# A change to a kernel

A Trainium2 kernel in Tile for eight cores. Each change is traced through the code before it is run; then its result is given, and at the end why.

## The inputs

From the reference program:

~~~python
kernel_name = 'mk_sandwich_d1_jaxref_r4_64e541'
~~~

The reference program's inputs, by name, type and shape, before any split over the cores:

~~~text
L0_attn_x: bfloat16 [2, 2048, 256]
L0_attn_Wq: bfloat16 [256, 256]
L0_attn_Wk: bfloat16 [256, 256]
L0_attn_Wv: bfloat16 [256, 256]
L0_attn_Wo: bfloat16 [256, 256]
L0_attn_q_norm_w: bfloat16 [16]
L0_attn_k_norm_w: bfloat16 [16]
L0_ffn_w1_w: bfloat16 [1024, 256]
L0_ffn_w1_s: bfloat16 [1024]
L0_ffn_w2_w: bfloat16 [1024, 256]
L0_ffn_w2_s: bfloat16 [1024]
L0_ffn_h1_w: bfloat16 [1024, 1024]
L0_ffn_h1_s: bfloat16 [1024]
L0_ffn_h2_w: bfloat16 [1024, 1024]
L0_ffn_h2_s: bfloat16 [1024]
L0_ffn_w3_w: bfloat16 [256, 1024]
L0_ffn_w3_s: bfloat16 [256]
~~~

## The kernel

This version passes the check below.

~~~python
import functools
import numpy as np
import ml_dtypes
import concourse.bass as bass
import concourse.tile as tile
from concourse import mybir
from concourse.libnrt import (
    TRN2_NUM_CORES_PER_NODE,
    PhysicalAddress,
    get_dma_mask_from_physical,
    logical_to_physical_core_id,
)
from concourse.kernels.custom_comms.subchip_allgather import CoreProgram, Write, plan as quad_plan
ACT = mybir.ActivationFunctionType
ALU = mybir.AluOpType
F32 = mybir.dt.float32
BF16 = mybir.dt.bfloat16
T, D, H, HD = 2048, 256, 16, 16
NCH = 4
HID = 1024
ALL8 = ("core_a", "core_b", "hbm")
GROUPS = [list(range(8))]
def input_shard_spec():
    return {
        "L0_attn_x": ("core_a", None, None),
        "L0_ffn_w1_w": (ALL8, None),
        "L0_ffn_w1_s": (ALL8,),
        "L0_ffn_w2_w": (ALL8, None),
        "L0_ffn_w2_s": (ALL8,),
        "L0_ffn_h1_w": (ALL8, None),
        "L0_ffn_h1_s": (ALL8,),
        "L0_ffn_h2_w": (ALL8, None),
        "L0_ffn_h2_s": (ALL8,),
        "L0_ffn_w3_w": (None, ALL8),
    }
@functools.cache
def chip_plan():
    node = TRN2_NUM_CORES_PER_NODE
    phys = [logical_to_physical_core_id(lg, 0, trn_type="TRN2") for lg in range(node)]
    progs = {}
    for lg, ps in enumerate(phys):
        first = lg - lg % 8
        masks = [(pd, get_dma_mask_from_physical(ps, pd)) for pd in phys[first : first + 8]]
        taken, writes = 0, {}
        for pd, mask in sorted(masks, key=lambda m: bin(m[1]).count("1")):
            mine = [e for e in range(16) if (mask & ~taken) >> e & 1][:2]
            assert len(mine) == 2
            engines = sum(1 << e for e in mine)
            taken |= engines
            writes[pd] = Write(pd, engines)
        progs[ps] = CoreProgram(ps, lg % 8, tuple(writes[pd] for pd, _ in masks))
    return tuple(progs[ph] for ph in range(node))
def _tables():
    inv = 1.0 / 10000.0 ** (np.arange(0, HD, 2, dtype=np.float32) / HD)
    fr = np.outer(np.arange(T, dtype=np.float32), inv).astype(np.float32)
    c, s = np.cos(fr), np.sin(fr)
    cos = np.concatenate([c, c], 1)
    sin = np.concatenate([-s, s], 1)
    cs = np.stack([cos, sin], 1)
    cs = cs.reshape(4, 4, 4, 32, 2, HD).transpose(2, 1, 3, 0, 4, 5)
    cs = cs.reshape(4, 128, NCH * 2 * HD)
    key = np.arange(128)[None, None, :]
    q = np.arange(32)[None, :, None] + 32 * np.arange(4)[:, None, None]
    m = np.where(key > q, -30000.0, 0.0)
    m = np.tile(m[:, None], (1, 4, 1, 1)).reshape(4, 128, 128)
    ident = np.eye(128)
    rep = np.tile(np.eye(32)[None, :, None, :], (4, 1, 4, 1)).reshape(128, 128)
    per_core = np.concatenate([cs, m], 2)
    return (
        per_core.astype(np.float32).astype(ml_dtypes.bfloat16),
        np.concatenate([ident, rep], 1).astype(ml_dtypes.bfloat16),
    )
def kernel(tc, ins, outs):
    nc = tc.nc
    x = ins["L0_attn_x"]
    out = outs[0]
    pc_np, id_np = _tables()
    pc_dram = nc.inline_tensor(pc_np, name="per_core_tables")
    id_dram = nc.inline_tensor(id_np, name="ident_tables")
    ET = mybir.EngineType
    pid = nc.sync.partition_id()
    r = nc.sync.snap(pid % 4)
    with tc.sbuf_pool(name="const", bufs=1) as const, tc.sbuf_pool(name="work", bufs=2) as work:
        xt = const.tile([128, NCH, D], BF16, name="xt")
        xv = x[0, :, :].rearrange("(j i r t) d -> r j i t d", j=4, i=4, r=4, t=32)
        tabs = const.tile([128, 128 + 128], BF16, name="tabs")
        idt = const.tile([128, 256], BF16, name="idt")
        for j in range(NCH):
            nc.sync.dma_start(
                out=xt[:, j, :],
                in_=xv[bass.ds(r, 1), j].rearrange("a i t d -> (a i) t d"),
            )
        nc.sync.dma_start(out=tabs[:], in_=pc_dram[bass.ds(r, 1), :, :].rearrange("a p f -> (a p) f"))
        nc.scalar.dma_start(out=idt[:], in_=id_dram[:, :])
        wqkv = const.tile([128, 2, 768], BF16, name="wqkv")
        for n, w in enumerate(("Wq", "Wk", "Wv")):
            nc.scalar.dma_start(
                out=wqkv[:, :, n * 256 : (n + 1) * 256],
                in_=ins["L0_attn_" + w][:, :].rearrange("(k p) o -> p k o", p=128),
            )
        nw = const.tile([128, 2, HD], BF16, name="nw")
        for n, w in enumerate(("q", "k")):
            nc.gpsimd.dma_start(
                out=nw[:, n, :], in_=ins[f"L0_attn_{w}_norm_w"][:].partition_broadcast(128)
            )
        wo = const.tile([128, 2, 256], BF16, name="wo")
        nc.scalar.dma_start(out=wo[:], in_=ins["L0_attn_Wo"][:, :].rearrange("(k p) o -> p k o", p=128))
        wn = const.tile([128, 2816], BF16, name="wn")
        sc = const.tile([128, 6], BF16, name="sc")
        nc.sync.dma_start(out=wn[:, 0:256], in_=ins["L0_ffn_w1_w"][:, :])
        nc.sync.dma_start(out=wn[:, 256:512], in_=ins["L0_ffn_w2_w"][:, :])
        nc.sync.dma_start(out=wn[:, 512:1536], in_=ins["L0_ffn_h1_w"][:, :])
        nc.sync.dma_start(out=wn[:, 1536:2560], in_=ins["L0_ffn_h2_w"][:, :])
        nc.sync.dma_start(
            out=wn[:, 2560:2816].rearrange("p (k o) -> p k o", k=2),
            in_=ins["L0_ffn_w3_w"][:, :].rearrange("(k p) o -> p k o", p=128),
        )
        for n, s in enumerate(("w1", "w2", "h1", "h2")):
            nc.gpsimd.dma_start(out=sc[:, n : n + 1], in_=ins[f"L0_ffn_{s}_s"][:].unsqueeze(1))
        nc.gpsimd.dma_start(out=sc[:, 4:6], in_=ins["L0_ffn_w3_s"][:].rearrange("(k p) -> p k", p=128))
        ident = idt[:, 0:128]
        irep = idt[:, 128:256].rearrange("p (g t) -> p g t", g=4)
        cs = tabs[:, 0:128].rearrange("p (j c d) -> p j c d", j=4, c=2)
        mk = tabs[:, 128:256]
        kr = [const.tile([128, 4, 4, 128], BF16, name=f"kr{j}") for j in range(NCH)]
        kt = [const.tile([128, 4, 4, 4, 32], BF16, name=f"kt{j}") for j in range(NCH)]
        vt = [const.tile([128, 4, H * 17], BF16, name=f"vt{j}") for j in range(NCH)]
        qt = const.tile([128, NCH, 4, 128], BF16, name="qt")
        snd = [const.tile([128, 512 + H * 17], BF16, name=f"snd{j}") for j in range(NCH)]
        qk = [const.tile([128, 2, H, 32], BF16, name=f"qk{j}") for j in range(NCH)]
        rope = const.tile([128, NCH, 2, 2, HD], BF16, name="rope")
        nws = const.tile([128, 2, HD], BF16, name="nws")
        wall = const.tile([128, 8, 2816], BF16, name="wall")
        wsnd = const.tile([128, 2816], BF16, name="wsnd")
        x1 = const.tile([128, NCH, D], F32, name="x1")
        ao = const.tile([128, NCH, D], BF16, name="ao")
        yo = const.tile([128, NCH, D], BF16, name="yo")
        eps6 = const.tile([128, 1], F32, name="eps6")
        eps5 = const.tile([128, 1], F32, name="eps5")
        nc.vector.memset(eps6[:], 1e-6)
        nc.vector.memset(eps5[:], 1e-5)
        nc.vector.tensor_copy(nws[:, :, 0:8], nw[:, :, 8:16])
        nc.vector.tensor_copy(nws[:, :, 8:16], nw[:, :, 0:8])
        for j in range(NCH):
            for n in range(2):
                nc.vector.tensor_mul(rope[:, j, 0, n, :], cs[:, j, 0, :], nw[:, n, :])
                nc.vector.tensor_mul(rope[:, j, 1, n, :], cs[:, j, 1, :], nws[:, n, :])
        for j in range(NCH):
            nc.gpsimd.memset(qk[j][:], 0.0)
            nc.gpsimd.memset(qk[j][:, 1, :, 16:17], 1.0)
            nc.gpsimd.memset(snd[j][:, 512:].rearrange("p (h e) -> p h e", e=17)[:, :, 16:17], 1.0)
        nc.scalar.preload_act_table_set("natural_log_exp_and_others")
        def rstd_of(dst, var, eps, scale=1.0):
            nc.scalar.activation(dst, var, ACT.Ln, bias=eps[:], scale=scale)
            nc.scalar.activation(dst, dst, ACT.Exp, scale=-0.5)
        def layernorm(dst, src, tag):
            st = work.tile([128, 6], F32, name=f"st_{tag}")
            mv = work.tile([128, 2], F32, name=f"mv_{tag}")
            rs = work.tile([128, 1], F32, name=f"rs_{tag}")
            nc.vector.bn_stats(st[:], src)
            nc.vector.bn_aggr(mv[:], st[:])
            rstd_of(rs[:], mv[:, 1:2], eps5)
            nc.vector.tensor_scalar(dst, src, mv[:, 0:1], rs[:], ALU.subtract, ALU.mult)
        with tc.psum_pool(name="ps0", bufs=2) as ps:
            for j in range(NCH):
                xn = work.tile([128, D], BF16, name="xn")
                layernorm(xn[:], xt[:, j, :], "x")
                tp = ps.tile([128, 2, 128], BF16, name="tp")
                for k in range(2):
                    nc.tensor.transpose(tp[:, k, :], xn[:, k * 128 : (k + 1) * 128], ident)
                xnt = work.tile([128, 2, 128], BF16, name="xnt")
                nc.vector.tensor_copy(xnt[:], tp[:])
                uqk = ps.tile([128, 2, H, HD], F32, name="uqk")
                uv = ps.tile([128, H, HD], F32, name="uv")
                for k in range(2):
                    nc.tensor.matmul(uqk[:], xnt[:, k, :], wqkv[:, k, 0:512], start=k == 0, stop=k == 1)
                for k in range(2):
                    nc.tensor.matmul(uv[:], xnt[:, k, :], wqkv[:, k, 512:768], start=k == 0, stop=k == 1)
                nc.vector.tensor_copy(
                    snd[j][:, 512:].rearrange("p (h e) -> p h e", e=17)[:, :, 0:16], uv[:]
                )
                sq = work.tile([128, 2 * H, HD], BF16, name="sq")
                nc.scalar.activation(sq[:], uqk[:].rearrange("p n h d -> p (n h) d"), ACT.Square)
                ss = work.tile([128, 2 * H], F32, name="ss")
                nc.vector.tensor_reduce(ss[:], sq[:], mybir.AxisListType.X, ALU.add)
                rs = work.tile([128, 2 * H], F32, name="rsqk")
                rstd_of(rs[:], ss[:], eps6, scale=1.0 / HD)
                un = work.tile([128, 2, H, HD], BF16, name="un")
                nc.vector.tensor_tensor(
                    un[:].rearrange("p n h d -> p (n h) d"),
                    uqk[:].rearrange("p n h d -> p (n h) d"),
                    rs[:].unsqueeze(2).to_broadcast([128, 2 * H, HD]),
                    ALU.mult,
                )
                t1 = work.tile([128, 2, H, HD], BF16, name="t1")
                t2 = work.tile([128, 2, H, HD], BF16, name="t2")
                for n in range(2):
                    nc.vector.tensor_mul(
                        t1[:, n], un[:, n], rope[:, j, 0, n, :].unsqueeze(1).to_broadcast([128, H, HD])
                    )
                    for hf in range(2):
                        o = slice(hf * 8, hf * 8 + 8)
                        i = slice(8 - hf * 8, 16 - hf * 8)
                        nc.vector.tensor_mul(
                            t2[:, n, :, o],
                            un[:, n, :, i],
                            rope[:, j, 1, n, o].unsqueeze(1).to_broadcast([128, H, 8]),
                        )
                    nc.vector.tensor_add(qk[j][:, n, :, 0:16], t1[:, n], t2[:, n])
                tq = ps.tile([128, 2, 4, 128], BF16, name="tq")
                for n in range(2):
                    for g in range(4):
                        nc.tensor.transpose(
                            tq[:, n, g, :],
                            qk[j][:, n, 4 * g : 4 * g + 4, :].rearrange("p h d -> p (h d)"),
                            ident,
                        )
                nc.vector.tensor_copy(qt[:, j], tq[:, 0])
                nc.vector.tensor_copy(snd[j][:, 0:512], tq[:, 1].rearrange("p g t -> p (g t)"))
            for n, (a, b) in enumerate(((0, 256), (256, 512), (512, 1536), (1536, 2560), (2560, 2688), (2688, 2816))):
                nc.vector.tensor_scalar(
                    wn[:, a:b], wn[:, a:b], sc[:, n : n + 1], 0.5 if n == 1 else 1.0, ALU.mult, ALU.mult
                )
            for b in range(0, 22, 8):
                m = min(8, 22 - b)
                tw = ps.tile([128, 8, 128], BF16, name="tq")
                for q in range(m):
                    nc.tensor.transpose(tw[:, q, :], wn[:, (b + q) * 128 : (b + q + 1) * 128], ident)
                nc.scalar.copy(wsnd[:, b * 128 : (b + m) * 128], tw[:, 0:m, :].rearrange("p a b -> p (a b)"))
        qp = quad_plan(4, 0)
        with tc.collective(replica_groups=GROUPS, shared_outs=[a[:] for a in kr + vt], sems=NCH, stream="kv") as cc:
            for arm in tc.SwitchCoreId([ET.Pool], n=128):
                me = qp[arm.pa.phys]
                o = me.rank
                for j in range(NCH):
                    trs = []
                    for w in me.writes:
                        pa = PhysicalAddress.from_phys(w.dst)
                        dst = lambda ap: bass.Dst(ap, rid=pa.rid, pnc=pa.pnc, write_sem=cc.sems[j].sem)
                        pieces = [([snd[j][:, 0:512]], [dst(kr[j][:, o, :, :].rearrange("p g t -> p (g t)"))])]
                        for i in range(4):
                            pieces.append(
                                (
                                    [snd[j][32 * i : 32 * i + 32, 512:]],
                                    [dst(vt[j][32 * o : 32 * o + 32, i, :])],
                                )
                            )
                        trs.append(bass.RemoteDMATransfer(dma_engine_mask=w.engines, pieces=pieces))
                    cc.remote_dma_fused(trs)
            for j in range(NCH):
                cc.wait_inc(cc.sems[j], 16, acquire=[kr[j][:], vt[j][:]])
        with tc.collective(replica_groups=GROUPS, shared_outs=[wall[:]], sems=1, stream="w") as cc:
            inc = cc.remote_dma_broadcast_einops(
                wall[:], wsnd[:], remote_sem=cc.sems[0], repeat="R p f -> S p R f"
            )
            cc.wait_inc(cc.sems[0], inc, acquire=[wall[:]])
        every = const.tile([128, 2, NCH, 4, D], BF16, name="every")
        xp = chip_plan()
        def gather(chunks, stream):
            with tc.collective(replica_groups=GROUPS, shared_outs=[every[:]], sems=1, stream=stream) as cc:
                for arm in tc.SwitchCoreId([ET.Pool], n=128):
                    me = xp[arm.pa.phys]
                    b, o = me.rank // 4, me.rank % 4
                    trs = []
                    for w in me.writes:
                        pa = PhysicalAddress.from_phys(w.dst)
                        pieces = [
                            (
                                [yo[32 * i : 32 * i + 32, j, :]],
                                [
                                    bass.Dst(
                                        every[32 * o : 32 * o + 32, b, j, i, :],
                                        rid=pa.rid,
                                        pnc=pa.pnc,
                                        write_sem=cc.sems[0].sem,
                                    )
                                ],
                            )
                            for j in chunks
                            for i in range(4)
                        ]
                        trs.append(bass.RemoteDMATransfer(dma_engine_mask=w.engines, pieces=pieces))
                    cc.remote_dma_fused(trs)
                cc.wait_inc(cc.sems[0], 16, acquire=[every[:]])
            for b in range(2):
                for j in chunks:
                    (nc.sync, nc.scalar)[b].dma_start(
                        out=out[b, :, :].rearrange("(j i p) d -> j p i d", j=4, i=4)[j], in_=every[:, b, j]
                    )
        I32 = mybir.dt.int32
        def ln_dve(dst, src, tag):
            st = work.tile([128, 6], F32, name=f"st_{tag}")
            mv = work.tile([128, 2], F32, name=f"mv_{tag}")
            nc.vector.bn_stats(st[:], src)
            nc.vector.bn_aggr(mv[:], st[:])
            v = work.tile([128, 1], F32, name=f"v_{tag}")
            y = work.tile([128, 1], F32, name=f"y_{tag}")
            a = work.tile([128, 1], F32, name=f"a_{tag}")
            nc.vector.tensor_scalar_add(v[:], mv[:, 1:2], 1e-5)
            nc.vector.tensor_scalar(
                y[:].bitcast(I32), v[:].bitcast(I32), -0.5, 1597463007.0, ALU.mult, ALU.add
            )
            for _ in range(3):
                nc.vector.tensor_scalar(a[:], y[:], y[:], v[:], ALU.mult, ALU.mult)
                nc.vector.tensor_scalar(a[:], a[:], -0.5, 1.5, ALU.mult, ALU.add)
                nc.vector.tensor_mul(y[:], y[:], a[:])
            nc.vector.tensor_scalar(dst, src, mv[:, 0:1], y[:], ALU.subtract, ALU.mult)
        with (
            tc.psum_pool(name="ps_s", bufs=2) as pss,
            tc.psum_pool(name="ps_o", bufs=1) as pso,
            tc.psum_pool(name="ps_f", bufs=2) as psf,
            tc.psum_pool(name="ps_m", bufs=1) as psm,
            tc.sbuf_pool(name="pt", bufs=3) as ptp,
            tc.sbuf_pool(name="ffn", bufs=2) as fp,
            tc.manual_schedule(engines={ET.PE, ET.Activation}),
        ):
            acts = {}
            def scores(j, kb, u, pt):
                kj, ki = kb // 4, kb % 4
                lo = 32 * ki if kj == j else 0
                nq = 128 - lo
                s_ps = pss.tile([128, 2, 512], F32, name="s_ps")
                for g in range(4):
                    for b in range(2):
                        rows = slice(64 * u + 32 * b, 64 * u + 32 * b + 32)
                        nc.tensor.matmul(
                            s_ps[:, b, g * nq : (g + 1) * nq],
                            kt[kj][rows, g, ki, :, :].rearrange("p o t -> p (o t)"),
                            qt[rows, j, g, lo:128],
                            start=g == 0,
                            stop=kj != j and g == 3,
                        )
                if kj == j:
                    for b in range(2):
                        rows = slice(64 * u + 32 * b, 64 * u + 32 * b + 32)
                        nc.tensor.matmul(
                            s_ps[:, b, 0 : 4 * nq].rearrange("p (g q) -> p g q", g=4)[:, :, 0:32],
                            mk[rows, :],
                            irep[rows],
                            start=False,
                            stop=True,
                        )
                nc.scalar.activation(
                    pt[:, 2 * u : 2 * u + 2, :, lo:128],
                    s_ps[:, :, 0 : 4 * nq].rearrange("p b (g q) -> p b g q", g=4),
                    ACT.Exp,
                    scale=0.25,
                )
            def values(j, kb, pt, o_ps):
                kj, ki = kb // 4, kb % 4
                last = kb == 4 * j + 3
                for hh in range(4):
                    for g in range(4):
                        h = 4 * g + hh
                        nc.tensor.matmul(
                            o_ps[:, h, :],
                            pt[:, hh, g, :],
                            vt[kj][:, ki, h * 17 : h * 17 + 17],
                            start=kb == 0 and h == 0,
                            stop=last and h == 15,
                        )
                if last:
                    rl = work.tile([128, H], F32, name="rl")
                    nc.vector.reciprocal(rl[:], o_ps[:, :, 16])
                    nc.vector.tensor_tensor(
                        ao[:, j, :].rearrange("p (h d) -> p h d", d=HD),
                        o_ps[:, :, 0:16],
                        rl[:].unsqueeze(2).to_broadcast([128, H, HD]),
                        ALU.mult,
                    )
            def transposed(src, name):
                tp = psm.tile([128, 2, 128], BF16, name="m")
                for k in range(2):
                    nc.tensor.transpose(tp[:, k, :], src[:, k * 128 : (k + 1) * 128], ident)
                dst = work.tile([128, 2, 128], BF16, name=name)
                nc.vector.tensor_copy(dst[:], tp[:])
                return dst
            def project(j):
                aot = transposed(ao[:, j, :], "aot")
                yield
                wo_ps = psm.tile([128, D], F32, name="m")
                for k in range(2):
                    nc.tensor.matmul(wo_ps[:], aot[:, k, :], wo[:, k, :], start=k == 0, stop=k == 1)
                yl = work.tile([128, D], F32, name="yl")
                ln_dve(yl[:], wo_ps[:], "wo")
                nc.vector.tensor_add(x1[:, j, :], yl[:], xt[:, j, :])
                xn = work.tile([128, D], BF16, name="xn2")
                ln_dve(xn[:], x1[:, j, :], "x1")
                yield
                yield
                acts["x", j] = transposed(xn[:], "xnt2")
                yield
            def glu(j):
                xnt = acts["x", j]
                a1 = fp.tile([128, 8, 128], BF16, name="a1")
                for hf in range(2):
                    pp = []
                    for n in range(2):
                        p = psf.tile([128, 4, 128], F32, name="f")
                        for o in range(4):
                            for k in range(2):
                                nc.tensor.matmul(
                                    p[:, o, :],
                                    wall[:, 4 * hf + o, n * 256 + k * 128 : n * 256 + k * 128 + 128],
                                    xnt[:, k, :],
                                    start=k == 0,
                                    stop=k == 1,
                                )
                        if n == 0:
                            th = fp.tile([128, 4, 128], F32, name="th")
                            nc.scalar.activation(th[:], p[:], ACT.Tanh, scale=0.5)
                            sl = fp.tile([128, 4, 128], F32, name="sl")
                            nc.vector.scalar_tensor_tensor(sl[:], th[:], 1.0, p[:], ALU.add, ALU.mult)
                        else:
                            nc.vector.tensor_mul(a1[:, 4 * hf : 4 * hf + 4, :], sl[:], p[:])
                        yield
                acts["a1", j] = a1
            def hidden(j, layer, direct=False):
                src = acts[f"a{layer + 1}", j]
                if direct:
                    dst = fp.tile([128, 8, 128], BF16, name=f"a{layer + 2}")
                else:
                    pre = fp.tile([128, 8, 128], F32, name="pre")
                for hf in range(2):
                    p = psf.tile([128, 4, 128], F32, name="f")
                    for o in range(4):
                        for k in range(8):
                            base = 512 + 1024 * layer + k * 128
                            nc.tensor.matmul(
                                p[:, o, :],
                                wall[:, 4 * hf + o, base : base + 128],
                                src[:, k, :],
                                start=k == 0,
                                stop=k == 7,
                            )
                        if o < 3:
                            yield
                    if direct:
                        nc.scalar.activation(dst[:, 4 * hf : 4 * hf + 4, :], p[:], ACT.Gelu)
                    else:
                        nc.vector.tensor_copy(pre[:, 4 * hf : 4 * hf + 4, :], p[:])
                    yield
                if direct:
                    acts[f"a{layer + 2}", j] = dst
                else:
                    acts["pre", j] = pre
            def gelu(j, layer):
                dst = fp.tile([128, 8, 128], BF16, name=f"a{layer + 2}")
                nc.scalar.activation(dst[:], acts["pre", j][:], ACT.Gelu)
                acts[f"a{layer + 2}", j] = dst
            def down(j):
                a3 = acts["a3", j]
                f_ps = psm.tile([128, D], F32, name="m")
                for k in range(8):
                    nc.tensor.matmul(f_ps[:], a3[:, k, :], wall[:, k, 2560:2816], start=k == 0, stop=k == 7)
                    if k == 3:
                        yield
                yl = work.tile([128, D], F32, name="yl2")
                ln_dve(yl[:], f_ps[:], "f")
                nc.vector.tensor_add(yo[:, j, :], yl[:], x1[:, j, :])
                yield
            def window(*what):
                for j, layer in what:
                    gelu(j, layer)
                yield
            def chain(*gens):
                for g in gens:
                    yield from g
            def attend(j, filler, pieces):
                nb = 4 * (j + 1)
                o_ps = pso.tile([128, H, 17], F32, name="o_ps")
                pts = {}
                done = 0
                for kb in range(nb + 1):
                    if kb < nb:
                        pt = pts[kb] = ptp.tile([128, 4, 4, 128], BF16, name="pt")
                        lo = 32 * (kb % 4) if kb // 4 == j else 0
                        if lo:
                            nc.gpsimd.memset(pt[:, :, :, 0:lo], 0.0)
                        scores(j, kb, 0, pt)
                        scores(j, kb, 1, pt)
                    if kb > 0:
                        values(j, kb - 1, pts.pop(kb - 1), o_ps)
                    want = pieces * (kb + 1) // (nb + 1)
                    while done < want:
                        if next(filler, "end") == "end":
                            break
                        done += 1
            def rest(filler):
                for _ in filler:
                    pass
            for j in range(NCH):
                for g in range(4):
                    (nc.vector if j < 2 else nc.gpsimd).tensor_copy(
                        kt[j][:, g].rearrange("p i o t -> p o i t"),
                        kr[j][:, :, g, :].rearrange("p o (i t) -> p o i t", i=4),
                    )
            attend(0, iter(()), 0)
            f = chain(project(0), glu(0), hidden(0, 0), window((0, 0)))
            attend(1, f, 17)
            rest(f)
            f = chain(project(1), hidden(0, 1), glu(1), hidden(1, 0), window((0, 1), (1, 0)))
            attend(2, f, 25)
            rest(f)
            f = chain(
                project(2), down(0), hidden(1, 1), glu(2), hidden(2, 0), window((1, 1), (2, 0)), down(1)
            )
            attend(3, f, 29)
            rest(f)
            p3, h2 = project(3), hidden(2, 1)
            for _ in p3:
                for _ in range(2):
                    next(h2, None)
            rest(h2)
            rest(glu(3))
            gelu(2, 1)
            rest(chain(hidden(3, 0, True), down(2), hidden(3, 1, True), down(3)))
        gather((0, 1, 2), "o1")
        gather((3,), "o2")
~~~

## The check

Each version is built for the chip and then run in the instruction-level simulator with its race detector on. The run must end, and the outputs must be finite and agree with the reference within bounds. A version can fail by a data race, a semaphore race, a deadlock, NaN or inf, wrong values, a read of memory that it has not written, or a refusal by the build. The simulator fills memory that was never written with NaN and refuses most reads of bytes that still belong to an earlier tile. Tile gives a tile its slot at its first write; tiles of one tag take their slots in the order in which the code first writes them, while other ready work may be reordered; a deadlock over slots is found when the kernel is built.

## Change 1, to the kernel above

~~~diff
--- before.py
+++ after.py
@@ -254,10 +254,10 @@
                 wall[:], wsnd[:], remote_sem=cc.sems[0], repeat="R p f -> S p R f"
             )
             cc.wait_inc(cc.sems[0], inc, acquire=[wall[:]])
-        every = const.tile([128, 2, NCH, 4, D], BF16, name="every")
+        every = [const.tile([128, 2, 4, D], BF16, name=f"every{j}") for j in range(NCH)]
         xp = chip_plan()
         def gather(chunks, stream):
-            with tc.collective(replica_groups=GROUPS, shared_outs=[every[:]], sems=1, stream=stream) as cc:
+            with tc.collective(replica_groups=GROUPS, shared_outs=[every[j][:] for j in chunks], sems=1, stream=stream) as cc:
                 for arm in tc.SwitchCoreId([ET.Pool], n=128):
                     me = xp[arm.pa.phys]
                     b, o = me.rank // 4, me.rank % 4
@@ -269,7 +269,7 @@
                                 [yo[32 * i : 32 * i + 32, j, :]],
                                 [
                                     bass.Dst(
-                                        every[32 * o : 32 * o + 32, b, j, i, :],
+                                        every[j][32 * o : 32 * o + 32, b, i, :],
                                         rid=pa.rid,
                                         pnc=pa.pnc,
                                         write_sem=cc.sems[0].sem,
@@ -281,11 +281,11 @@
                         ]
                         trs.append(bass.RemoteDMATransfer(dma_engine_mask=w.engines, pieces=pieces))
                     cc.remote_dma_fused(trs)
-                cc.wait_inc(cc.sems[0], 16, acquire=[every[:]])
+                cc.wait_inc(cc.sems[0], 16, acquire=[every[j][:] for j in chunks])
             for b in range(2):
                 for j in chunks:
                     (nc.sync, nc.scalar)[b].dma_start(
-                        out=out[b, :, :].rearrange("(j i p) d -> j p i d", j=4, i=4)[j], in_=every[:, b, j]
+                        out=out[b, :, :].rearrange("(j i p) d -> j p i d", j=4, i=4)[j], in_=every[j][:, b]
                     )
         I32 = mybir.dt.int32
         def ln_dve(dst, src, tag):
@@ -293,17 +293,18 @@
             mv = work.tile([128, 2], F32, name=f"mv_{tag}")
             nc.vector.bn_stats(st[:], src)
             nc.vector.bn_aggr(mv[:], st[:])
+            c = 0.703952253
+            sv = 1.0 / (0.5 * c**3) ** 2
             v = work.tile([128, 1], F32, name=f"v_{tag}")
             y = work.tile([128, 1], F32, name=f"y_{tag}")
             a = work.tile([128, 1], F32, name=f"a_{tag}")
-            nc.vector.tensor_scalar_add(v[:], mv[:, 1:2], 1e-5)
+            nc.vector.tensor_scalar(v[:], mv[:, 1:2], sv, sv * 1e-5, ALU.mult, ALU.add)
             nc.vector.tensor_scalar(
-                y[:].bitcast(I32), v[:].bitcast(I32), -0.5, 1597463007.0, ALU.mult, ALU.add
+                y[:].bitcast(I32), v[:].bitcast(I32), -0.5, float(0x5F1FFFF9), ALU.mult, ALU.add
             )
-            for _ in range(3):
-                nc.vector.tensor_scalar(a[:], y[:], y[:], v[:], ALU.mult, ALU.mult)
-                nc.vector.tensor_scalar(a[:], a[:], -0.5, 1.5, ALU.mult, ALU.add)
-                nc.vector.tensor_mul(y[:], y[:], a[:])
+            for k in (2.38924456, 3.0 / c**2):
+                nc.vector.scalar_tensor_tensor(a[:], y[:], v[:], y[:], ALU.mult, ALU.mult)
+                nc.vector.scalar_tensor_tensor(y[:], a[:], k, y[:], ALU.subtract, ALU.mult)
             nc.vector.tensor_scalar(dst, src, mv[:, 0:1], y[:], ALU.subtract, ALU.mult)
         with (
             tc.psum_pool(name="ps_s", bufs=2) as pss,
@@ -466,26 +467,35 @@
             def chain(*gens):
                 for g in gens:
                     yield from g
-            def attend(j, filler, pieces):
+            blocks = [(j, kb) for j in range(NCH) for kb in range(4 * (j + 1))]
+            o_tiles = {}
+            def block_values(n, pts):
+                j, kb = blocks[n]
+                if kb == 0:
+                    o_tiles[j] = pso.tile([128, H, 17], F32, name="o_ps")
+                values(j, kb, pts.pop(n), o_tiles[j])
+            def attend(j, filler, pieces, aux, pts):
                 nb = 4 * (j + 1)
-                o_ps = pso.tile([128, H, 17], F32, name="o_ps")
-                pts = {}
                 done = 0
-                for kb in range(nb + 1):
-                    if kb < nb:
-                        pt = pts[kb] = ptp.tile([128, 4, 4, 128], BF16, name="pt")
-                        lo = 32 * (kb % 4) if kb // 4 == j else 0
-                        if lo:
-                            nc.gpsimd.memset(pt[:, :, :, 0:lo], 0.0)
-                        scores(j, kb, 0, pt)
-                        scores(j, kb, 1, pt)
-                    if kb > 0:
-                        values(j, kb - 1, pts.pop(kb - 1), o_ps)
-                    want = pieces * (kb + 1) // (nb + 1)
-                    while done < want:
-                        if next(filler, "end") == "end":
-                            break
+                for kb in range(nb):
+                    n = blocks.index((j, kb))
+                    pt = pts[n] = ptp.tile([128, 4, 4, 128], BF16, name="pt")
+                    lo = 32 * (kb % 4) if kb // 4 == j else 0
+                    if lo:
+                        nc.gpsimd.memset(pt[:, :, :, 0:lo], 0.0)
+                    scores(j, kb, 0, pt)
+                    scores(j, kb, 1, pt)
+                    if n > 0:
+                        block_values(n - 1, pts)
+                    if kb:
+                        next(aux, None)
+                    want = pieces * (kb + 1) // nb
+                    while done < want and next(filler, "end") != "end":
                         done += 1
+            def wait_for(gen, steps):
+                for _ in range(steps):
+                    yield
+                rest(gen)
             def rest(filler):
                 for _ in filler:
                     pass
@@ -495,19 +505,23 @@
                         kt[j][:, g].rearrange("p i o t -> p o i t"),
                         kr[j][:, :, g, :].rearrange("p o (i t) -> p o i t", i=4),
                     )
-            attend(0, iter(()), 0)
-            f = chain(project(0), glu(0), hidden(0, 0), window((0, 0)))
-            attend(1, f, 17)
-            rest(f)
-            f = chain(project(1), hidden(0, 1), glu(1), hidden(1, 0), window((0, 1), (1, 0)))
-            attend(2, f, 25)
-            rest(f)
-            f = chain(
-                project(2), down(0), hidden(1, 1), glu(2), hidden(2, 0), window((1, 1), (2, 0)), down(1)
-            )
-            attend(3, f, 29)
-            rest(f)
+            pts = {}
+            attend(0, iter(()), 0, iter(()), pts)
+            p = project(0)
+            f = chain(wait_for(p, 4), glu(0), hidden(0, 0))
+            attend(1, f, 16, p, pts)
+            rest(chain(f, window((0, 0))))
+            p = project(1)
+            f = chain(hidden(0, 1), glu(1), hidden(1, 0))
+            attend(2, f, 20, p, pts)
+            rest(chain(f, window((0, 1), (1, 0))))
+            p = project(2)
+            f = chain(down(0), hidden(1, 1), glu(2), hidden(2, 0))
+            attend(3, f, 22, p, pts)
+            rest(chain(f, window((1, 1), (2, 0))))
+            block_values(len(blocks) - 1, pts)
             p3, h2 = project(3), hidden(2, 1)
+            rest(down(1))
             for _ in p3:
                 for _ in range(2):
                     next(h2, None)
~~~

### Trace

**Step 1. Hunks in order.**
- Hunk 1: `every` becomes four tiles `every0` to `every3` of `[128, 2, 4, D]`. `shared_outs`, the `bass.Dst` index, the `acquire` list and the output DMA source follow.
- Hunk 2: `ln_dve` gets constants `c` and `sv`, a new seed constant, and two `scalar_tensor_tensor` rounds in place of three rounds of three instructions. Tiles `v`, `y`, `a` keep their shapes.
- Hunk 3: `attend` loses its trailing trip. Values run one block late across chunk borders through `blocks`, `o_tiles`, `block_values` and a shared `pts`. A second generator `aux` is advanced inside the loop. `wait_for` is new.
- Hunk 4: the driver passes `project(j)` as `aux`, moves `window` and `down(1)`, and changes piece counts to 16, 20 and 22. PSUM tags touched: `s_ps` (bufs 2), `o_ps` (bufs 1), `f` (bufs 2), `m` (bufs 1).

**Step 2. Gather tiles.** Bytes per partition were 2·4·4·256·2 = 16384. They are now four tiles of 2·4·256·2 = 4096, so the total is unchanged. For chunk j the destination `every[j][32 * o : 32 * o + 32, b, i, :]` is 32 partitions by 256 elements, matching `yo[32 * i : 32 * i + 32, j, :]`. The read `every[j][:, b]` is `[128, 4, D]`, matching `p i d` on the DRAM side. Senders b = 0, 1 and o = 0 to 3 cover every row of each tile before `wait_inc(..., 16, acquire=[every[j][:] for j in chunks])`. The second collective touches only `every[3]`, which the first neither writes nor reads. Nothing is left unwritten here.

**Step 3. Arithmetic of `ln_dve`.** Does the missing factor c, and the flipped sign, come out right? c² = 0.49555, c³ = 0.34884, 0.5·c³ = 0.17442, and sv is about 32.87. With v = sv·(var + 1e-5):
- Round 1 gives y1' = (v·y0² − 2.38924456)·y0, which is −y1/c for y1 = c·y0·(2.38924456 − v·y0²).
- Round 2 has a = v·y1²/c², and y2 = (a − 3/c²)·(−y1/c) = y1·(3 − v·y1²)/c³.
- That is a Newton step 0.5·y1·(3 − v·y1²) divided by 0.5·c³, so y2 = rsqrt(v)/0.17442 = rsqrt(var + 1e-5).

The sign is restored by the second round. The integer seed loses low bits because the Trainium skill's VectorE page says integer operands are exact only below 2^24. A rounding of about 128 in the bit pattern is a relative error near 1e-5 in a seed already off by percents. With a first-round error below about 1e-3, the second round leaves about 1e-6. Values hold.

Legality: `scalar_tensor_tensor(a[:], y[:], v[:], y[:], ...)` has SBUF inputs all starting at partition 0, so quadrants agree. The operand order matches `scalar_tensor_tensor(sl[:], th[:], 1.0, p[:], ...)`. Writing `y` over its own one-column input is elementwise.

**Step 4. Block pipelining.** `blocks` has 4 + 8 + 12 + 16 = 40 entries. Chunk 1 starts at n = 4, chunk 2 at 12, chunk 3 at 24.
- n = 0: scores only.
- n = 4 (j = 1, kb = 0): scores(1, 0), then `block_values(3, pts)` closes chunk 0 and writes `ao[:, 0, :]`.
- n = 5: `block_values(4)` makes a new `o_ps`. Its slot is released by the reciprocal and multiply of chunk 0, which only need matmuls already issued.
- n = 39: scores, values 38; afterwards `block_values(len(blocks) - 1, pts)` does 39 before `project(3)`.

At most two `pt` tiles are live against bufs 3. `if kb: next(aux, None)` starts the projection at kb = 1, after `ao` of the previous chunk was written at kb = 0. Order is sound.

**Step 5. attend(1), fillers.** Pieces: 4 (wait) + 4 (`glu`) + 8 (`hidden`) = 16 over nb = 8, so 2 per trip. kb = 0 and 1 consume the four empty yields, with one `aux` step at kb = 1. kb = 2 takes the second `aux` step, then the filler's fifth call runs `rest(gen)`, which drains `project(0)` and sets `acts["x", 0]` before `glu(0)`. After trip 7, `rest(chain(f, window((0, 0))))` resumes `hidden`, sets `acts["pre", 0]`, then runs `gelu`. Only `project` uses tag `m` here, and each of its `m` tiles is finished within one step: `transposed` ends with its copy, and `wo_ps` is read by `ln_dve` before the next yield.

**Step 6. attend(2), fillers.** want = 20·(kb + 1)//12 gives 1, 3, 5, 6, 8, 10. `glu(1)` begins at piece 9, at kb = 5. The fourth `aux` step, which sets `acts["x", 1]`, is at kb = 4. No missing key. The fillers `hidden` and `glu` use `psf` tag `f`, so `m` is again held only by `project(1)`.

**Step 7. attend(3), fillers, tag `m`.** The filler now begins with `down(0)`, which also takes `m`, and `down` has a yield inside its accumulation: `if k == 3: yield`. Can `project(2)` ask for `m` in that gap?
- kb = 0 (n = 24): scores, `block_values(23)`, no `aux`. want = 22·1//16 = 1. One call of the filler: `f_ps = psm.tile([128, D], F32, name="m")`, matmuls k = 0 to 3, then yield. `f_ps` holds the slot with matmuls 4 to 7 and the `ln_dve` reads not yet emitted.
- kb = 1 (n = 25): scores, `block_values(24)`, then `next(aux, None)`. It enters `project(2)`, which calls `transposed(ao[:, 2, :], "aot")`. That makes `tp = psm.tile([128, 2, 128], BF16, name="m")` and issues `nc.tensor.transpose(tp[:, k, :], ...)`.
- Only after that does the filler get its second call (want = 22·2//16 = 2), emitting matmuls k = 4 to 7 into `f_ps`.

Could `tp` have its own bank? `psm` is built with `bufs=1`, and both tiles carry the name `m`. The banks add up as `s_ps` 2·2 = 4, `o_ps` 1, `f` 2, `m` 1, total 8, the whole of the PSUM per the Trainium skill's PSUM page. There is no ninth bank.

Could PE run matmuls 4 to 7 first? The block is under `tc.manual_schedule(engines={ET.PE, ET.Activation})`, so PE keeps code order. The transpose into `tp` needs the slot of `f_ps`. That slot is released only after all accessors of `f_ps`, including matmuls 4 to 7, which stand behind the transpose on PE. This is a closed cycle.

**Step 8. Remaining places.** `rest(down(1))` runs to the end before `project(3)`, so no overlap on `m` there. `acts["a3", 1]` is set by `window((1, 1), (2, 0))` before it. `hidden(2, 1)` interleaved with `project(3)` uses `f` only.

**Step 9. Weighing.** The gather split, the new reciprocal root and the shifted values all hold. The one fault is in step 7: a half-finished `f_ps` and the new `tp` contend for the single `m` slot on an in-order PE. It depends on no timing, since piece counts fix the code order. The forecast is that the build finds a deadlock over slots before anything runs.

Verdict before the run: it deadlocks (chance of passing: 3 in 100).

### Result

The version deadlocked.

~~~text
concourse.bass_interp.DeadlockException: Deadlock detected!
Tile m_2418 (needed by I-2419, InstMatmult from kernel.py::375) is waiting for a slot of tag 'm' (without tag= or offset=, a tile's tag is its name) of pool 'ps_m' (bufs=1); all of that tag's slots are held by m_2375.
If the tiles on a line above must be live at the same time, raise bufs= for their tag or give some of them another tag.
Core 0, ins I-2420, InstMatmult from kernel.py::375 deadlocked waiting for instruction I-2419, InstMatmult from kernel.py::375 to start in instruction I-2420
Core 0, ins I-2422, InstTensorCopy from kernel.py::377 deadlocked waiting for instruction I-2419, InstMatmult from kernel.py::375 to complete in instruction I-2422
Core 0, ins I-2422, InstTensorCopy from kernel.py::377 deadlocked waiting for instruction I-2420, InstMatmult from kernel.py::375 to complete in instruction I-2422
Core 0, ins I-2423, InstMatmult from kernel.py::456 deadlocked waiting for instruction I-2420, InstMatmult from kernel.py::375 to start in instruction I-2423
Core 0, ins I-2424, InstMatmult from kernel.py::456 deadlocked waiting for instruction I-2423, InstMatmult from kernel.py::456 to start in instruction I-2424
Core 0, ins I-2425, InstMatmult from kernel.py::456 deadlocked waiting for instruction I-2424, InstMatmult from kernel.py::456 to start in instruction I-2425
Core 0, ins I-2430, InstBNStats from kernel.py::294 deadlocked waiting for instruction I-2426, InstMatmult from kernel.py::456 to complete in instruction I-2430
Core 0, ins I-2431, InstBNStatsAggregate from kernel.py::295 deadlocked waiting for instruction I-2430, InstBNStats from kernel.py::294 to complete in instruction I-2431
Core 0, ins I-2435, InstTensorScalarPtr from kernel.py::301 deadlocked waiting for instruction I-2431
~~~

## Trying a fix

Step 7 found this fault: m_2375 is `f_ps` of `down(0)`, m_2418 is `tp` of `project(2)`, and I-2423 is the first matmul still owed to `f_ps`. The repair must keep `down(0)` from opening until `project(2)` has finished with its `m` tiles.

~~~diff
--- before.py
+++ after.py
@@ -517,5 +517,5 @@
             rest(chain(f, window((0, 1), (1, 0))))
             p = project(2)
-            f = chain(down(0), hidden(1, 1), glu(2), hidden(2, 0))
+            f = chain(hidden(1, 1), down(0), glu(2), hidden(2, 0))
             attend(3, f, 22, p, pts)
             rest(chain(f, window((1, 1), (2, 0))))
~~~

`project(2)` takes its last `m` tile in its fourth step, at kb = 4. `hidden(1, 1)` fills pieces 1 to 8, through kb = 5, so `down(0)` opens at piece 9, at kb = 6. The total stays 22 and `glu(2)` still follows `acts["x", 2]`. The `a3` tile of chunk 0 lives longer, but `a3` has two slots and its next tile comes in the later window. The remaining risk is a fault hidden in the arithmetic or the gathers. Chance of passing: 90 in 100.

The patched version passed the check.

The pass confirms that `down(0)` after `hidden(1, 1)` breaks the cycle, though the patched version was not run on a chip. The patch cures the fault and keeps the change; `down(0)` merely joins the attention later. "The repair must keep `down(0)` from opening" is too strong: it suffices that nothing asks for an `m` tile while `f_ps` is unfinished. No other printed place needs mending, and no unchanged hunk was tested alone.

## Why change 1 failed

The rule is that a `bufs=1` slot frees only after every access of its tile, so no access may stand behind the next tile's first write on an engine kept in code order. Here `psm` gives tag `m` one slot and `tc.manual_schedule` keeps PE in code order. The message shows the transpose of `project(2)` waiting for the slot of `f_ps`, and I-2423, which still has to write `f_ps`, waiting behind the transposes. The first kernel had the same yield in `down`, but there `chain(project(2), down(0), ...)` finished the projection before `down(0)` began.

On a chip. The build stops while the instructions are being ordered, so no program exists and nothing reaches a chip.

The trace in hindsight. The forecast was right, and by the true cause. Step 7 decided it: it carried the filler and `aux` through kb = 0 and kb = 1, and tested both escapes, a second slot and a reordering on PE. The message bears out its answer that PE does not run matmuls 4 to 7 first. The pass of the patched version, which keeps the `every` split, the new `ln_dve` and the shifted `block_values`, supports steps 2 to 6 in the simulator. No second fault showed.

To carry over. When a change takes one generator out of a chain and advances it beside another, list every yield at which unfinished tiles hold all the slots of a tag, which one tile does where `bufs=1`. Then check, trip by trip, whether the other generator asks for that tag there while the engine keeps code order.
